# A change to a kernel

A Trainium2 kernel in raw Bass. Each change is traced through the code before it is run; then its result is given, and at the end why.

## The inputs

The reference program's inputs, by name, type and shape:

~~~text
x: float32 [16, 128, 256]
ctx_2048: float32 [16, 128, 256]
L0_xattn_Wh: float32 [2, 128, 128]
L0_xattn_wg_w: float32 [256, 256]
L0_xattn_wo_w: float32 [256, 256]
L0_xattn_gn_gamma: float32 [256]
L0_xattn_gn_beta: float32 [256]
L0_ffn_gate_w: float32 [8, 256]
L0_ffn_w_gate: float32 [8, 256, 176]
L0_ffn_w_up: float32 [8, 256, 176]
L0_ffn_w_down: float32 [8, 176, 256]
L0_ffn_shgate_w: float32 [256]
L0_ffn_shw_gate: float32 [256, 352]
L0_ffn_shw_up: float32 [256, 352]
L0_ffn_shw_down: float32 [352, 256]
L1_xattn_theta_w: float32 [64, 128]
L1_xattn_theta_b: float32 [64]
L1_xattn_phi_w: float32 [64, 128]
L1_xattn_phi_b: float32 [64]
L1_xattn_g_w: float32 [64, 128]
L1_xattn_g_b: float32 [64]
L1_xattn_ln_gamma: float32 [64, 256]
L1_xattn_ln_beta: float32 [64, 256]
L1_xattn_out_w: float32 [128, 64]
L1_xattn_out_b: float32 [128]
L1_ffn_w_gate: float32 [1024, 256]
L1_ffn_w_up: float32 [1024, 256]
L1_ffn_w_down: float32 [256, 1024]
~~~

## The kernel

This version passes the check below. Parts that the changes do not touch are left out, as marked.

~~~python
from contextlib import ExitStack
import concourse.bass as bass
from concourse import mybir
ALU = mybir.AluOpType
ACT = mybir.ActivationFunctionType
AX = mybir.AxisListType
F32 = mybir.dt.float32
F32R = mybir.dt.float32r
BF16 = mybir.dt.bfloat16
P = 128
NB = 16
D = 256
DC = D // P
HEADS, HD = 2, 128
NE, HE, HS = 8, 176, 352
HID = NE * HE + HS
NCH = -(-HID // P)
CH = [min(P, HID - P * j) for j in range(NCH)]
NROUTE = NE + 1
GT = 4
NG = NB // GT
GN = GT * P
WPACK = 2 * DC * HID + NCH * D
WSTEP = WPACK // NB
LAT = 64
INNER = 1024
IC = INNER // P
LN_EPS, GN_EPS, Q_EPS = 1e-5, 1e-3, 1e-5
ROUND = 12582912.0
assert WPACK % NB == 0
def steps(eng, count, stages, peel=0):
    deepest = max(lag for lag, _ in stages)
    def peeled(i):
        for lag, f in stages:
            if 0 <= i - lag < count:
                f((i - lag) // 2, (i - lag) % 2)
    first = max(deepest + deepest % 2 + 2, peel)
    for i in range(first):
        peeled(i)
    with eng.Fori(first // 2, count // 2) as t:
        for u in range(2):
            for lag, f in stages:
                f(t + (u - lag) // 2, (u - lag) % 2)
    for i in range(count, count + deepest):
        peeled(i)
def entry(tile, t, u):
    rest = " ".join("abc"[: len(tile.shape) - 2])
    v = tile.rearrange(f"p (t u) {rest} -> p t u {rest}", u=2)
    return v[:, bass.ds(t, 1), u].rearrange(f"p o {rest} -> p (o {rest.split()[0]}) {' '.join(rest.split()[1:])}")
class Core:
    def __init__(self, nc, stack):
        self.nc, self.stack, self.sems = nc, stack, []
    def sb(self, name, shape, dt=F32, stack=None):
        return (stack or self.stack).enter_context(self.nc.sbuf_tensor(name, shape, dt))
    def sem(self, name):
        self.sems.append(self.nc.alloc_semaphore(name=name))
        return self.sems[-1]
    def sem2(self, name):
        return [self.sem(f"{name}{u}") for u in range(2)]
    def end(self):
        self.nc.all_engine_barrier()
        self.nc.clear_and_free_semaphores(self.sems)
        self.nc.all_engine_barrier()
class Norm:
    def __init__(self, core, name, rows=P):
        self.stats = core.sb(f"{name}_stats", [rows, 2, 6])
        self.mv = core.sb(f"{name}_mv", [rows, 2, 2])
        self.ve = core.sb(f"{name}_ve", [rows, 2])
        self.rstd = core.sb(f"{name}_rstd", [rows, 2])
        self.stats_done = core.sem2(f"{name}_stats_done")
        self.mv_done = core.sem2(f"{name}_mv_done")
        self.ve_done = core.sem2(f"{name}_ve_done")
        self.rstd_done = core.sem2(f"{name}_rstd_done")
        self.h_done = core.sem2(f"{name}_h_done")
def two(ap, n=D):
    return ap[:, 0:n].rearrange("p (c n) -> p c n", c=2)
def norm_stats(dve, n, src, t, u, base=0):
    dve.bn_stats(n.stats[:, u], src).then_inc(n.stats_done[u], 1)
def stats_landed(dve, n, t, u, base=0):
    if not isinstance(t, int):
        dve.wait_ge(n.stats_done[u], t + base + 1)
def norm_aggr(dve, n, t, u, eps, base=0):
    if isinstance(t, int):
        dve.wait_ge(n.stats_done[u], t + base + 1)
    dve.bn_aggr(n.mv[:, u], n.stats[:, u]).then_inc(n.mv_done[u], 1)
    dve.wait_ge(n.mv_done[u], t + base + 1)
    dve.wait_ge(n.rstd_done[u], t + base)
    dve.tensor_scalar(n.ve[:, u:u + 1], n.mv[:, u, 1:2], eps, None, ALU.add).then_inc(n.ve_done[u], 1)
def norm_rstd(pool, n, half, t, u, base=0):
    pool.wait_ge(n.ve_done[u], t + base + 1)
    pool.tensor_tensor(n.rstd[:, u:u + 1], n.ve[:, u:u + 1], half[:, u:u + 1], ALU.pow).then_inc(n.rstd_done[u], 1)
def normalise(dve, n, out, src, t, u, base=0):
    dve.wait_ge(n.rstd_done[u], t + base + 1)
    dve.tensor_scalar(out, src, n.mv[:, u, 0:1], n.rstd[:, u:u + 1], ALU.subtract, ALU.mult).then_inc(n.h_done[u], 1)
def program(nc, a, out, upto="all"):
    with ExitStack() as stack:
        whole = Core(nc, stack)
        bank = [stack.enter_context(nc.psum_tensor(f"bank{i}", [P, 512], F32)) for i in range(8)]
# ... lines 99 to 104 left out
        if upto == "B":
            with nc.Block() as block:
                @block.sync
                def _(sp):
                    done = nc.alloc_semaphore(name="done")
                    sp.dma_start(out["x2"], x[:]).then_inc(done, 16)
                    sp.wait_ge(done, 16)
# ... lines 112 to 114 left out
def first_layers(nc, a, core, bank, x, ident, identb, half):
    sb, sem, sem2 = core.sb, core.sem, core.sem2
    h = sb("h", [P, 2, D])
    ln, gn = Norm(core, "ln"), Norm(core, "gn")
    s1 = ExitStack()
    v = sb("v", [P, NB, D], F32, s1)
# ... lines 121 to 125 left out
    h2_lo = sb("h2_lo", [P, NB, DC, P], F32R, s2)
    gates = sb("gates", [3 * NROUTE, NB, P], BF16, s2)
    spread = sb("spread", [3 * NROUTE, NCH * P], BF16, s2)
    before = sb("before", [P, NE, NE], F32, s2)
    s3 = ExitStack()
    w_raw = sb("w_raw", [P, 2, WSTEP], F32, s3)
    ctxT = sb("ctxT", [P, 2, HEADS, P], F32, s3)
    hT = sb("hT", [P, 2, DC, P], F32, s3)
    r = sb("r", [P, 2, HEADS, P], F32, s3)
    wh = sb("wh", [P, HEADS, HD], F32, s3)
    whT = sb("whT", [P, HEADS, HD], F32, s3)
    whwh = sb("whwh", [P, HEADS, HD], F32, s3)
    wg = sb("wg", [P, DC, D], F32, s3)
    wo = sb("wo", [P, DC, D], F32, s3)
    decayT = sb("decayT", [P, HEADS, P], F32, s3)
    attT = sb("attT", [P, HEADS, P], F32, s3)
    gamma = sb("gamma", [P, D], F32, s3)
    beta = sb("beta", [P, D], F32, s3)
    nmr = sb("nmr", [P, 2], F32, s3)
    router = sb("router", [P, DC, P], F32, s3)
    router_hi = sb("router_hi", [P, DC, P], F32R, s3)
    router_lo = sb("router_lo", [P, DC, P], F32R, s3)
    y = sb("y", [P, 2, D], F32, s3)
    yb = sb("yb", [P, 2, D], F32, s3)
    prod = sb("prod", [P, 2, D], F32, s3)
    prodT = sb("prodT", [P, 2, DC, P], F32, s3)
    s3.close()
    s5 = ExitStack()
    silu_g = sb("silu_g", [P, 2, GN], F32, s5)
    act_f = sb("act_f", [P, 2, GN], F32, s5)
    act_hi = sb("act_hi", [P, 2, GN], F32R, s5)
    act_lo = sb("act_lo", [P, 2, GN], F32R, s5)
    gate3 = sb("gate3", [P, NB, 3 * NROUTE], BF16, s5)
    s5.close()
    lgT = v[0:NROUTE, :, 0:P]
    lg = v[:, :, P:P + NROUTE]
    gate = v[:, :, P + 16:P + 16 + NROUTE]
    rest = v[:, :, P + 32:P + 32 + NROUTE]
    above = w[:, :, 0:NE * NE].rearrange("p b (e f) -> p b e f", e=NE)
    equal = w[:, :, NE * NE:2 * NE * NE].rearrange("p b (e f) -> p b e f", e=NE)
    rank = w[:, :, P:P + NE]
    chosen = w[:, :, P + 16:P + 16 + NROUTE]
    mine = w[:, :, P + 32:P + 32 + NE]
    middle = w[:, :, P + 48:P + 49]
    s2.close()
    s1.close()
    consts_in = sem("consts_in")
    cast_in = sem("cast_in")
    x_in = sem2("x_in")
    ctxT_in = sem2("ctxT_in")
    wraw_in = sem2("wraw_in")
    exponents = sem("exponents")
    wh_ready = sem("wh_ready")
    whwh_done = sem("whwh_done")
    hT_done = sem2("hT_done")
    hT_copied = sem2("hT_copied")
    v_done = sem2("v_done")
    v_copied = sem2("v_copied")
    r_done = sem2("r_done")
    r_copied = sem2("r_copied")
    w_done = sem2("w_done")
    w_copied = sem2("w_copied")
    scored = sem2("scored")
    whi_done = sem2("whi_done")
    wlo_done = sem2("wlo_done")
    att_masked = sem("att_masked")
    att_done = sem("att_done")
    router_split = sem("router_split")
    o_done = sem2("o_done")
    nmr_done = sem2("nmr_done")
    y_done = sem2("y_done")
    yg_done = sem2("yg_done")
    yb_done = sem2("yb_done")
    prod_done = sem2("prod_done")
    prodT_done = sem2("prodT_done")
    prodT_copied = sem2("prodT_copied")
    delta_done = sem2("delta_done")
    x1_done = sem2("x1_done")
    h2T_done = sem2("h2T_done")
    h2hi_done = sem2("h2hi_done")
    h2lo_done = sem2("h2lo_done")
    logitsT_done = sem("logitsT_done")
    logitsT_copied = sem("logitsT_copied")
    logits_done = sem("logits_done")
    routing = sem("routing")
    tanh_done = sem("tanh_done")
    gate3_done = sem("gate3_done")
    gatesT_done = sem("gatesT_done")
    gatesT_copied = sem("gatesT_copied")
    g_done = sem2("g_done")
    u_done = sem2("u_done")
    spread_done = sem2("spread_done")
    silu_done = sem2("silu_done")
    su_done = sem2("su_done")
    act_done = sem2("act_done")
    acthi_done = sem2("acthi_done")
    actlo_done = sem2("actlo_done")
    down_done = sem2("down_done")
    x2_done = sem("x2_done")
    psT, psV, psR, psW = [bank[0], bank[1]], bank[2], bank[3], bank[4]
    psS = [bank[5], bank[6]]
    psO, psPT, psD, psHT = [bank[0], bank[1]], bank[2], bank[3], [bank[4], bank[7]]
    psG, psU, psC, psY = bank[0:2], bank[2:4], bank[4:6], bank[6:8]
    def tokens(ap, g, c):
        return ap[:].rearrange("p (g b) c s -> p g b c s", g=NG)[:, bass.ds(g, 1), :, c].rearrange("p o b s -> p (o b) s")
    core.stack.callback(core.end)
    block = core.stack.enter_context(nc.Block())
    ROUTED = 12
    @block.sync
    def _(sp):
        for dst, src in ((ident, "ident"), (whT, "whT"), (wh, "wh")):
            sp.dma_start(dst[:], a[src]).then_inc(consts_in, 16)
        for dst, src in ((wg, "wg"), (decayT, "decayT"), (wo, "wo"), (gamma, "gamma"), (beta, "beta"), (router, "router"), (before, "before")):
            sp.dma_start(dst[:], a[src]).then_inc(consts_in, 16)
        def load_x(t, u):
            sp.wait_ge(x_in[u], 16 * t)
            sp.dma_start(entry(x[:], t, u), a["x"].rearrange("(t u) p d -> t u p d", u=2)[bass.ds(t, 1), u].rearrange("o p d -> p (o d)")).then_inc(x_in[u], 16)
        def load_ctxT(t, u):
            sp.wait_ge(ctxT_in[u], 16 * t)
            sp.wait_ge(scored[u], t)
            sp.dma_start(ctxT[:, u], a["ctxT"].rearrange("p (t u) h s -> p t u h s", u=2)[:, bass.ds(t, 1), u].rearrange("p o h s -> p (o h) s")).then_inc(ctxT_in[u], 16)
        steps(sp, NB, [(0, load_x), (2, load_ctxT)])
    @block.vector
    def _(dve):
        dve.wait_ge(consts_in, 10 * 16)
        dve.wait_ge(whwh_done, 1)
        dve.tensor_copy(whwh[:], two(bank[0])).then_inc(wh_ready, 1)
        def s_stats(t, u):
            dve.wait_ge(x_in[u], 16 * (t + 1))
            dve.wait_ge(ln.h_done[u], t)
            norm_stats(dve, ln, entry(x[:], t, u), t, u)
        def s_aggr(t, u):
            norm_aggr(dve, ln, t, u, LN_EPS)
        def s_h(t, u):
            stats_landed(dve, ln, t + u, 1 - u)
            dve.wait_ge(hT_done[u], t)
            normalise(dve, ln, h[:, u], entry(x[:], t, u), t, u)
        def s_w(t, u):
            dve.wait_ge(w_done[u], t + 1)
            dve.tensor_scalar(entry(w[:], t, u), psW[:, 0:D], 0.0, None, ALU.max).then_inc(w_copied[u], 1)
        steps(dve, NB, [(0, s_stats), (1, s_h), (0, s_aggr), (2, s_w)])
        for u in range(2):
            dve.wait_ge(scored[u], NB // 2)
        for k in range(HEADS):
            dve.tensor_tensor(attT[:, k], psS[k][:, 0:P], decayT[:, k], ALU.mult).then_inc(att_masked, 1)
        dve.wait_ge(att_masked, HEADS)
        dve.scalar_tensor_tensor(out=attT[:], in0=attT[:], scalar=-1.0, in1=attT[:], op0=ALU.mult, op1=ALU.max).then_inc(att_masked, 1)
        dve.wait_ge(att_masked, HEADS + 1)
        dve.tensor_scalar(attT[:], attT[:], 1.0, None, ALU.max).then_inc(att_done, 1)
        def s_h2(t, u):
            dve.wait_ge(h2T_done[u], t)
            normalise(dve, ln, h[:, u], entry(x[:], t, u), t, u, NB // 2)
        def s_prod(t, u):
            stats_landed(dve, ln, t + u - 1, 1 - u, NB // 2)
            dve.wait_ge(yb_done[u], t + 1)
            dve.wait_ge(prodT_done[u], t)
            dve.tensor_tensor(prod[:, u], y[:, u], entry(w[:], t, u), ALU.mult).then_inc(prod_done[u], 1)
        def s_x1(t, u):
            dve.wait_ge(delta_done[u], t + 1)
            dve.tensor_tensor(entry(x[:], t, u), psD[:, 0:D], entry(x[:], t, u), ALU.add).then_inc(x1_done[u], 1)
        def s_stats2(t, u):
            if isinstance(t, int):
                dve.wait_ge(x1_done[u], t + 1)
            norm_stats(dve, ln, entry(x[:], t, u), t, u, NB // 2)
        def s_lo(t, u):
            if not isinstance(t, int):
                dve.wait_ge(x1_done[u], t + 2)
            dve.wait_ge(h2hi_done[u], t + 1)
            dve.tensor_tensor(entry(h2_lo[:], t, u), two(psHT[u]), entry(h2_hi[:], t, u).bitcast(F32),
                              ALU.subtract).then_inc(h2lo_done[u], 1)
        def s_aggr2(t, u):
            norm_aggr(dve, ln, t, u, LN_EPS, NB // 2)
        def s_gstats(t, u):
            dve.wait_ge(o_done[u], t + 1)
            norm_stats(dve, gn, psO[u][:, 0:D], t, u)
        def s_nmr(t, u):
            stats_landed(dve, gn, t + u, 1 - u)
            dve.wait_ge(gn.rstd_done[u], t + 1)
            dve.wait_ge(y_done[u], t)
            dve.scalar_tensor_tensor(out=nmr[:, u:u + 1], in0=gn.mv[:, u, 0:1], scalar=-1.0, in1=gn.rstd[:, u:u + 1],
                                     op0=ALU.mult, op1=ALU.mult).then_inc(nmr_done[u], 1)
        def s_gaggr(t, u):
            norm_aggr(dve, gn, t, u, GN_EPS)
        steps(dve, NB, [(5, s_h2), (4, s_x1), (6, s_lo), (4, s_stats2), (3, s_prod), (4, s_aggr2), (0, s_gstats), (1, s_nmr), (0, s_gaggr)])
        step = [0]
        def then(op):
            step[0] += 1
            op.then_inc(routing, 1)
            dve.wait_ge(routing, step[0])
        dve.wait_ge(logits_done, 1)
        then(dve.tensor_copy(lg, bank[0][:, 0:16 * NB].rearrange("p (b e) -> p b e", b=NB)[:, :, 0:NROUTE]))
        other = lg[:, :, 0:NE].unsqueeze(2).to_broadcast([P, NB, NE, NE])
        own = lg[:, :, 0:NE].unsqueeze(3).to_broadcast([P, NB, NE, NE])
        dve.memset(chosen, 0.5).then_inc(routing, 1)
        dve.tensor_tensor(above, other, own, ALU.is_gt).then_inc(routing, 1)
        step[0] += 2
        then(dve.tensor_tensor(equal, other, own, ALU.is_equal))
        then(dve.tensor_tensor(equal, equal, before[:].unsqueeze(1).to_broadcast([P, NB, NE, NE]), ALU.mult))
        then(dve.tensor_tensor(above, above, equal, ALU.add))
        then(dve.tensor_reduce(rank, above, AX.X, ALU.add))
        then(dve.tensor_scalar(chosen[:, :, 0:NE], rank, 2.0, 0.5, ALU.is_lt, ALU.mult))
        then(dve.tensor_tensor(mine, chosen[:, :, 0:NE], lg[:, :, 0:NE], ALU.mult))
        then(dve.tensor_reduce(middle, mine, AX.X, ALU.add))
        then(dve.tensor_tensor(gate[:, :, 0:NE], lg[:, :, 0:NE], middle.to_broadcast([P, NB, NE]), ALU.subtract))
        then(dve.tensor_scalar(gate[:, :, NE:NROUTE], lg[:, :, NE:NROUTE], 0.5, None, ALU.mult))
        dve.wait_ge(tanh_done, 1)
        then(dve.scalar_tensor_tensor(out=gate, in0=gate, scalar=1.0, in1=chosen, op0=ALU.add, op1=ALU.mult))
        for q in range(3):
            part = gate3[:, :, q * NROUTE:(q + 1) * NROUTE]
            then(dve.tensor_copy(part, gate if q == 0 else rest))
            if q < 2:
                then(dve.tensor_tensor(rest, gate if q == 0 else rest, part, ALU.subtract))
        dve.sem_inc(gate3_done, 1)
        dve.wait_ge(gatesT_done, 1)
        for k in range(2):
            dve.tensor_copy(gates[:, 8 * k:8 * (k + 1)], bank[2 + k][0:3 * NROUTE, :].bitcast(BF16).rearrange("q (b s) -> q b s", b=8)).then_inc(gatesT_copied, 1)
        for u in range(2):
            dve.sem_inc(su_done[u], 1)
            dve.sem_inc(act_done[u], 1)
        dve.sem_inc(x2_done, 1)
        def weigh(g, j):
            u, n, m = j % 2, 7 * g + j // 2, CH[j]
            dve.wait_ge(silu_done[u], n + 2)
            dve.wait_ge(u_done[u], n + 1)
            dve.wait_ge(acthi_done[u], n + 1)
            dve.wait_ge(actlo_done[u], n + 1)
            dve.tensor_tensor(act_f[0:m, u], silu_g[0:m, u], psU[u][0:m, :], ALU.mult).then_inc(su_done[u], 1)
            dve.wait_ge(su_done[u], n + 2)
            dve.wait_ge(spread_done[u], n + 1)
            dve.tensor_tensor(act_f[0:m, u], act_f[0:m, u], psC[u][0:m, :], ALU.mult).then_inc(act_done[u], 1)
        with dve.Fori(0, NG) as g:
            for j in range(NCH):
                weigh(g, j)
            for u in range(2):
                dve.wait_ge(down_done[u], 7 * g + 8)
            for k in range(2):
                xs = x[:].rearrange("p (g i) d -> p g i d", g=NG)[:, bass.ds(g, 1), 2 * k:2 * k + 2].rearrange("p o i d -> p (o i d)")
                dve.tensor_tensor(xs, psY[k][:, :], xs, ALU.add).then_inc(x2_done, 1)
    @block.gpsimd
    def _(pool):
        pool.dma_start(identb[:], a["ident"]).then_inc(cast_in, 16)
        pool.dma_start(spread[:], a["spread"]).then_inc(cast_in, 16)
        pool.memset(half[:], -0.5).then_inc(exponents, 1)
        pool.wait_ge(exponents, 1)
        def s_rstd(t, u):
            norm_rstd(pool, ln, half, t, u)
        def s_wlo(t, u):
            pool.wait_ge(whi_done[u], t + 1)
            pool.tensor_tensor(entry(w_lo[:].rearrange("p (b n) -> p b n", b=NB), t, u), w_raw[:, u],
                               entry(w_hi[:].rearrange("p (b n) -> p b n", b=NB), t, u).bitcast(F32), ALU.subtract).then_inc(wlo_done[u], 1)
        steps(pool, NB, [(0, s_rstd), (2, s_wlo)])
        pool.wait_ge(router_split, 1)
        pool.tensor_tensor(router_lo[:], router[:], router_hi[:].bitcast(F32), ALU.subtract).then_inc(router_split, 1)
        def s_rstd2(t, u):
            norm_rstd(pool, ln, half, t, u, NB // 2)
        def s_affine(t, u):
            pool.wait_ge(y_done[u], t + 1)
            pool.tensor_tensor(y[:, u], y[:, u], gamma[:], ALU.mult).then_inc(yg_done[u], 1)
            pool.wait_ge(yg_done[u], t + 1)
            pool.tensor_tensor(y[:, u], y[:, u], beta[:], ALU.add).then_inc(yb_done[u], 1)
        def s_grstd(t, u):
            norm_rstd(pool, gn, half, t, u)
        steps(pool, NB, [(4, s_rstd2), (2, s_affine), (0, s_grstd)])
        for u in range(2):
            pool.sem_inc(actlo_done[u], 1)
        def low(g, j):
            u, n, m = j % 2, 7 * g + j // 2, CH[j]
            pool.wait_ge(acthi_done[u], n + 2)
            pool.tensor_tensor(act_lo[0:m, u], act_f[0:m, u], act_hi[0:m, u].bitcast(F32), ALU.subtract).then_inc(actlo_done[u], 1)
        with pool.Fori(0, NG) as g:
            for j in range(NCH):
                low(g, j)
    @block.scalar
    def _(act):
        def s_hT(t, u):
            act.wait_ge(hT_done[u], t + 1)
            act.wait_ge(w_done[u], t)
            act.activation(hT[:, u], two(psT[u]), ACT.Copy).then_inc(hT_copied[u], 1)
        def s_v(t, u):
            act.wait_ge(v_done[u], t + 1)
            act.activation(entry(v[:], t, u), psV[:, 0:D], ACT.Copy).then_inc(v_copied[u], 1)
        def s_r(t, u):
            act.wait_ge(r_done[u], t + 1)
            act.wait_ge(scored[u], t)
            act.activation(r[:, u], two(psR), ACT.Copy).then_inc(r_copied[u], 1)
        def load_wraw(t, u):
            act.wait_ge(wraw_in[u], 16 * t)
            act.wait_ge(wlo_done[u], t)
            act.dma_start(w_raw[:, u], a["wpack"].rearrange("p (t u n) -> p t u n", u=2, n=WSTEP)[:, bass.ds(t, 1), u].rearrange("p o n -> p (o n)")).then_inc(wraw_in[u], 16)
        def s_whi(t, u):
            act.wait_ge(wraw_in[u], 16 * (t + 1))
            act.activation(entry(w_hi[:].rearrange("p (b n) -> p b n", b=NB), t, u), w_raw[:, u], ACT.Copy).then_inc(whi_done[u], 1)
        steps(act, NB, [(1, s_hT), (2, s_v), (2, s_r), (0, load_wraw), (1, s_whi)])
        act.activation(router_hi[:], router[:], ACT.Copy).then_inc(router_split, 1)
        def s_h2hi(t, u):
            act.wait_ge(h2T_done[u], t + 1)
            act.activation(entry(h2_hi[:], t, u), two(psHT[u]), ACT.Copy).then_inc(h2hi_done[u], 1)
        def s_prodT(t, u):
            act.wait_ge(prodT_done[u], t + 1)
            act.wait_ge(delta_done[u], t)
            act.activation(prodT[:, u], two(psPT), ACT.Copy).then_inc(prodT_copied[u], 1)
        def s_y(t, u):
            act.wait_ge(nmr_done[u], t + 1)
            act.wait_ge(prod_done[u], t)
            act.activation(y[:, u], psO[u][:, 0:D], ACT.Identity, bias=nmr[:, u:u + 1],
                           scale=gn.rstd[:, u:u + 1]).then_inc(y_done[u], 1)
        steps(act, NB, [(5, s_h2hi), (3, s_prodT), (1, s_y)])
        for g in range(NG):
            act.wait_ge(logitsT_done, g + 1)
            act.activation(lgT[:, GT * g:GT * (g + 1)], bank[5 + g % 2][0:NROUTE, :].rearrange("q (b s) -> q b s", b=GT), ACT.Copy).then_inc(logitsT_copied, 1)
        act.wait_ge(routing, ROUTED)
        act.activation(gate, gate, ACT.Tanh).then_inc(tanh_done, 1)
        for u in range(2):
            act.sem_inc(silu_done[u], 1)
            act.sem_inc(acthi_done[u], 1)
        def silu(g, j):
            u, n, m = j % 2, 7 * g + j // 2, CH[j]
            act.wait_ge(g_done[u], n + 1)
            act.wait_ge(su_done[u], n + 1)
            act.activation(silu_g[0:m, u], psG[u][0:m, :], ACT.Silu).then_inc(silu_done[u], 1)
        def high(g, j):
            u, n, m = j % 2, 7 * g + j // 2, CH[j]
            act.wait_ge(act_done[u], n + 2)
            act.wait_ge(down_done[u], n + 1)
            act.activation(act_hi[0:m, u], act_f[0:m, u], ACT.Copy).then_inc(acthi_done[u], 1)
        with act.Fori(0, NG) as g:
            for j in range(NCH):
                silu(g, j)
                if j:
                    high(g, j - 1)
            high(g, NCH - 1)
    @block.tensor
    def _(pe):
        pe.wait_ge(consts_in, 10 * 16)
        for k in range(HEADS):
            mm = pe.matmul(bank[0][:, k * P:(k + 1) * P], whT[:, k], whT[:, k], start=True, stop=True)
        mm.then_inc(whwh_done, 1)
        pe.wait_ge(wh_ready, 1)
        def s_T(t, u):
            pe.wait_ge(ln.h_done[u], t + 1)
            pe.wait_ge(hT_copied[u], t)
            for c in range(DC):
                mm = pe.transpose(psT[u][:, c * P:(c + 1) * P], h[:, u, c * P:(c + 1) * P], ident[:])
            mm.then_inc(hT_done[u], 1)
        def s_main(t, u):
            pe.wait_ge(ctxT_in[u], 16 * (t + 1))
            pe.wait_ge(v_copied[1 - u], t + u)
            for k in range(HEADS):
                mm = pe.matmul(psV[:, k * P:(k + 1) * P], ctxT[:, u, k], wh[:, k], start=True, stop=True)
            mm.then_inc(v_done[u], 1)
            pe.wait_ge(hT_copied[u], t + 1)
            pe.wait_ge(r_copied[1 - u], t + u)
            for k in range(HEADS):
                mm = pe.matmul(psR[:, k * P:(k + 1) * P], whwh[:, k], hT[:, u, k], start=True, stop=True)
            mm.then_inc(r_done[u], 1)
            pe.wait_ge(w_copied[1 - u], t + u)
            for c in range(DC):
                mm = pe.matmul(psW[:, 0:D], hT[:, u, c], wg[:, c], start=(c == 0), stop=(c == DC - 1))
            mm.then_inc(w_done[u], 1)
            pe.wait_ge(r_copied[u], t + 1)
            first = isinstance(t, int) and t == 0 and u == 0
            last = isinstance(t, int) and t == NB // 2 - 1 and u == 1
            for k in range(HEADS):
                mm = pe.matmul(psS[k][:, 0:P], ctxT[:, u, k], r[:, u, k], start=first, stop=last, skip_group_check=True)
            mm.then_inc(scored[u], 1)
        steps(pe, NB, [(1, s_T), (2, s_main)], peel=4)
        def s_h2T(t, u):
            pe.wait_ge(ln.h_done[u], t + NB // 2 + 1)
            pe.wait_ge(h2lo_done[u], t)
            for c in range(DC):
                mm = pe.transpose(psHT[u][:, c * P:(c + 1) * P], h[:, u, c * P:(c + 1) * P], ident[:])
            mm.then_inc(h2T_done[u], 1)
        def s_wo(t, u):
            pe.wait_ge(prodT_copied[u], t + 1)
            pe.wait_ge(x1_done[1 - u], t + u)
            for c in range(DC):
                mm = pe.matmul(psD[:, 0:D], prodT[:, u, c], wo[:, c], start=(c == 0), stop=(c == DC - 1))
            mm.then_inc(delta_done[u], 1)
        def s_pT(t, u):
            pe.wait_ge(prod_done[u], t + 1)
            pe.wait_ge(prodT_copied[1 - u], t + u)
            for c in range(DC):
                mm = pe.transpose(psPT[:, c * P:(c + 1) * P], prod[:, u, c * P:(c + 1) * P], ident[:])
            mm.then_inc(prodT_done[u], 1)
        def s_o(t, u):
            pe.wait_ge(y_done[u], t)
            for k in range(HEADS):
                mm = pe.matmul(psO[u][:, k * HD:(k + 1) * HD], attT[:, k], entry(v[:], t, u)[:, k * HD:(k + 1) * HD],
                               start=True, stop=True)
            mm.then_inc(o_done[u], 1)
        for u in range(2):
            pe.wait_ge(v_copied[u], NB // 2)
            pe.wait_ge(w_copied[u], NB // 2)
        pe.wait_ge(att_done, 1)
        steps(pe, NB, [(5, s_h2T), (4, s_wo), (3, s_pT), (0, s_o)])
        pe.wait_ge(router_split, 2)
        for u in range(2):
            pe.wait_ge(h2lo_done[u], NB // 2)
        for g in range(NG):
            if g >= 2:
                pe.wait_ge(logitsT_copied, g - 1)
            n = 0
            for c in range(DC):
                for wt, xt in ((router_hi, h2_hi), (router_hi, h2_lo), (router_lo, h2_hi)):
                    mm = pe.matmul(bank[5 + g % 2][:, :], wt[:, c], xt[:, GT * g:GT * (g + 1), c], start=(n == 0), stop=(n == 5))
                    n += 1
            mm.then_inc(logitsT_done, 1)
        pe.wait_ge(logitsT_copied, NG)
        for b in range(NB):
            mm = pe.transpose(bank[0][:, 16 * b:16 * b + NROUTE], lgT[:, b], ident[0:NROUTE, 0:NROUTE])
        mm.then_inc(logits_done, 1)
        pe.wait_ge(gate3_done, 1)
        pe.wait_ge(cast_in, 32)
        for b in range(NB):
            mm = pe.transpose(bank[2 + b // 8][0:3 * NROUTE, :].bitcast(BF16)[:, (b % 8) * P:(b % 8 + 1) * P], gate3[:, b], identb[:])
        mm.then_inc(gatesT_done, 1)
        pe.wait_ge(gatesT_copied, 2)
        for u in range(2):
            pe.sem_inc(down_done[u], 1)
        def up(g, j):
            u, n, m = j % 2, 7 * g + j // 2, CH[j]
            pe.wait_ge(act_done[u], n + 1)
            for ps, base, free, done in ((psG, 0, silu_done, g_done), (psU, DC * HID, su_done, u_done)):
                pe.wait_ge(free[u], n + 1)
                i = 0
                for c in range(DC):
                    cols = base + c * HID + j * P
                    for wt, xt in ((w_hi, h2_hi), (w_hi, h2_lo), (w_lo, h2_hi)):
                        mm = pe.matmul(ps[u][0:m, :], wt[:, cols:cols + m], tokens(xt, g, c), start=(i == 0), stop=(i == 5))
                        i += 1
                mm.then_inc(done[u], 1)
            pe.matmul(psC[u][0:m, :], spread[:, j * P:j * P + m], gates[:].rearrange("q (g b) s -> q g (b s)", g=NG)[:, bass.ds(g, 1)].rearrange("q o n -> q (o n)"),
                      start=True, stop=True).then_inc(spread_done[u], 1)
        def down(g, j):
            u, n, m = j % 2, 7 * g + j // 2, CH[j]
            pe.wait_ge(actlo_done[u], n + 2)
            if j == 0:
                pe.wait_ge(x2_done, 2 * g + 1)
            cols = 2 * DC * HID + j * D
            for i in range(GT):
                for q, (at, wt) in enumerate(((act_hi, w_hi), (act_hi, w_lo), (act_lo, w_hi))):
                    mm = pe.matmul(psY[i // 2][:, (i % 2) * D:(i % 2 + 1) * D], at[0:m, u, i * P:(i + 1) * P], wt[0:m, cols:cols + D],
                                   start=(j == 0 and q == 0 and i % 2 == 0), stop=(j == NCH - 1 and q == 2 and i % 2 == 1),
                                   skip_group_check=True)
            mm.then_inc(down_done[u], 1)
        with pe.Fori(0, NG) as g:
            for j in range(NCH):
                up(g, j)
                if j:
                    down(g, j - 1)
            down(g, NCH - 1)
def last_layers(nc, a, out, core, bank, x, ident, identb, half):
    sb, sem, sem2 = core.sb, core.sem, core.sem2
    h = sb("h_late", [P, 2, D])
    ln = Norm(core, "ln_late")
    lnq = Norm(core, "ln_quant")
    thetaw, phiw, gw = (sb(n, [P, LAT], F32) for n in ("thetaw", "phiw", "gw"))
    outw = sb("outw", [LAT, P], F32)
    thetab, phib, gb = (sb(n, [LAT, 1], F32) for n in ("thetab", "phib", "gb"))
    outb = sb("outb", [P, 1], F32)
    lngamma, lnbeta = (sb(n, [LAT, D], F32) for n in ("lngamma", "lnbeta"))
    mean64 = sb("mean64", [LAT, P], F32)
    phi = sb("phi", [LAT, 2, D], F32)
    theta = sb("theta", [LAT, 2, D], F32)
    gx = sb("gx", [P, 2, 2, LAT], F32)
    negmax = sb("negmax", [P, 2, 2], F32)
    prob = sb("prob", [P, 2, 2, D], F32)
    probsum = sb("probsum", [P, 2, 2], F32)
    probinv = sb("probinv", [P, 2, 2], F32)
    probT = sb("probT", [P, 2, 2, D], F32)
    tx = sb("tx", [LAT, 2, D], F32)
    tstats = sb("tstats", [LAT, 2, 6], F32)
    tmv = sb("tmv", [LAT, 2, 2], F32)
    tall = sb("tall", [LAT, 2, 2], F32)
    tneg = sb("tneg", [LAT, 2], F32)
    tve = sb("tve", [LAT, 2], F32)
    trstd = sb("trstd", [LAT, 2], F32)
    ty = sb("ty", [LAT, 2, D], F32)
    th = sb("th", [LAT, 2, D], F32)
    xc = sb("xc", [P, 2, D], F32)
    hmax = sb("hmax", [P, 2, 4], F32)
    yscale = sb("yscale", [P, 2, 2], F32)
    qf = sb("qf", [P, 2, D], F32)
    xq = sb("xq", [P, 2, D], BF16)
    xqT = sb("xqT", [P, 2, DC, P], BF16)
    silu2 = sb("silu2", [P, 2, INNER], F32)
    gu = sb("gu", [P, 2, INNER], F32)
    gus = sb("gus", [P, 2, 5], F32)
    oscale = sb("oscale", [P, 2], F32)
    hq = sb("hq", [P, 2, INNER], BF16)
    hqT = sb("hqT", [P, 2, IC, P], BF16)
    x4 = sb("x4", [P, 2, D], F32)
    ones = sb("ones", [P, P], F32)
    roundc = sb("roundc", [P, 1], F32)
    ctxn = sb("ctxn", [P, NB, D], F32)
    wraw2 = [sb(f"wraw2{i}", [P, 2048], F32) for i in range(3)]
    wq = [sb(f"wq{i}", [P, 2048], BF16) for i in range(3)]
    wabs = sb("wabs", [P, 4], F32)
    wscale = sb("wscale", [P, 4], F32)
    winv = sb("winv", [P, 4], F32)
    late_in = sem("late_in")
    late_set = sem("late_set")
    wabs_done = sem("wabs_done")
    wtotal_done = sem("wtotal_done")
    winv_done = sem("winv_done")
    wrounded = sem("wrounded")
    wclipped = sem("wclipped")
    wq_done = sem("wq_done")
    proj_done = sem2("proj_done")
    gx_psum = sem2("gx_psum")
    proj_copied = sem2("proj_copied")
    gx_copied = sem2("gx_copied")
    score_done = sem2("score_done")
    max_done = sem2("max_done")
    exp_done = sem2("exp_done")
    inv_done = sem2("inv_done")
    prob_done = sem2("prob_done")
    probT_done = sem2("probT_done")
    probT_copied = sem2("probT_copied")
    pv_done = sem2("pv_done")
    tx_done = sem2("tx_done")
    tstats_done = sem2("tstats_done")
    tstep = sem2("tstep")
    tmean_done = sem2("tmean_done")
    tve_done = sem2("tve_done")
    trstd_done = sem2("trstd_done")
    ty_done = sem2("ty_done")
    th_done = sem2("th_done")
    out_done = sem2("out_done")
    xc_done = sem2("xc_done")
    x3_done = sem2("x3_done")
    hmax_done = sem2("hmax_done")
    qscale_done = sem2("qscale_done")
    qf_done = sem2("qf_done")
    xq_done = sem2("xq_done")
# ... lines 661 to 677 left out
    LATE_IN = 14 * 16
# ... lines 679 to 681 left out
    def _(sp):
# ... lines 683 to 691 left out
        def store(t, u):
            sp.wait_ge(x4_done[u], t + 1)
            sp.dma_start(out.rearrange("(t u) p d -> t u p d", u=2)[bass.ds(t, 1), u].rearrange("o p d -> p (o d)"), x4[:, u]).then_inc(stored[u], 16)
        steps(sp, NB, [(0, store)])
        for u in range(2):
            sp.wait_ge(stored[u], 16 * NB // 2)
    @block.vector
    def _(dve):
# ... lines 700 to 704 left out
        def c_stats(t, u):
            norm_stats(dve, ln, entry(x[:], t, u), t, u)
        def c_h(t, u):
            stats_landed(dve, ln, t + u, 1 - u)
            dve.wait_ge(gx_psum[u], t)
            normalise(dve, ln, h[:, u], entry(x[:], t, u), t, u)
        def c_aggr(t, u):
            norm_aggr(dve, ln, t, u, LN_EPS)
        def c_max(t, u):
            dve.wait_ge(score_done[u], t + 1)
            dve.wait_ge(exp_done[u], t)
            dve.tensor_reduce(negmax[:, u], two(psScore[u], 512), AX.X, ALU.max, negate=True).then_inc(max_done[u], 1)
        def c_prob(t, u):
            dve.wait_ge(exp_done[u], t + 1)
            dve.reciprocal(probinv[:, u], probsum[:, u]).then_inc(inv_done[u], 1)
            dve.wait_ge(inv_done[u], t + 1)
            for k in range(2):
                op = dve.tensor_scalar(prob[:, u, k], prob[:, u, k], probinv[:, u, k:k + 1], None, ALU.mult)
            op.then_inc(prob_done[u], 1)
        def c_gx(t, u):
            dve.wait_ge(gx_psum[u], t + 1)
            if not (isinstance(t, int) and t == NB // 2 - 1 and u == 1):
                dve.wait_ge(gx_psum[1 - u], t + u + 1)
            dve.wait_ge(pv_done[u], t)
            dve.tensor_copy(gx[:, u], two(psGx[:, u * 2 * LAT:(u + 1) * 2 * LAT], 2 * LAT)).then_inc(gx_copied[u], 1)
        def c_tstats(t, u):
            dve.wait_ge(tx_done[u], t + 1)
            dve.bn_stats(tstats[:, u], tx[:, u]).then_inc(tstats_done[u], 1)
        def c_var(t, u):
            if not isinstance(t, int):
                dve.wait_ge(tstats_done[1 - u], t + u + 1)
            dve.wait_ge(tmean_done[u], t + 1)
            dve.tensor_copy(tall[:, u], psMean[0:LAT, 0:2]).then_inc(tstep[u], 1)
            dve.wait_ge(tstep[u], 4 * t + 3)
            dve.scalar_tensor_tensor(out=tneg[:, u:u + 1], in0=tall[:, u, 0:1], scalar=tall[:, u, 0:1], in1=tall[:, u, 1:2],
                                     op0=ALU.mult, op1=ALU.subtract).then_inc(tstep[u], 1)
            dve.wait_ge(tstep[u], 4 * t + 4)
            dve.tensor_scalar(tve[:, u:u + 1], tneg[:, u:u + 1], -1.0, LN_EPS, ALU.mult, ALU.add).then_inc(tve_done[u], 1)
        def c_taggr(t, u):
            if isinstance(t, int):
                dve.wait_ge(tstats_done[u], t + 1)
            dve.bn_aggr(tmv[:, u], tstats[:, u]).then_inc(tstep[u], 1)
            dve.wait_ge(tstep[u], 4 * t + 1)
            dve.scalar_tensor_tensor(out=tmv[:, u, 1:2], in0=tmv[:, u, 0:1], scalar=tmv[:, u, 0:1], in1=tmv[:, u, 1:2],
                                     op0=ALU.mult, op1=ALU.add).then_inc(tstep[u], 1)
        def c_x3(t, u):
            dve.wait_ge(out_done[u], t + 1)
            dve.wait_ge(xc_done[u], t + 1)
            dve.scalar_tensor_tensor(out=entry(x[:], t, u), in0=psOut[:, 0:D], scalar=outb[:, 0:1], in1=xc[:, u],
                                     op0=ALU.add, op1=ALU.add).then_inc(x3_done[u], 1)
        def c_y(t, u):
            dve.wait_ge(th_done[u], t)
            dve.scalar_tensor_tensor(out=ty[:, u], in0=tx[:, u], scalar=tall[:, u, 0:1], in1=lngamma[:],
                                     op0=ALU.subtract, op1=ALU.mult).then_inc(ty_done[u], 1)
            dve.wait_ge(ty_done[u], 2 * t + 1)
            dve.wait_ge(trstd_done[u], t + 1)
            dve.scalar_tensor_tensor(out=ty[:, u], in0=ty[:, u], scalar=trstd[:, u:u + 1], in1=lnbeta[:],
                                     op0=ALU.mult, op1=ALU.add).then_inc(ty_done[u], 1)
        steps(dve, NB, [(3, c_gx), (0, c_stats), (1, c_h), (0, c_aggr), (2, c_max), (3, c_prob), (4, c_tstats), (5, c_var),
                        (4, c_taggr), (6, c_x3), (5, c_y)])
        dve.wait_ge(late_set, 4)
# ... lines 766 to 776 left out
        def d_stats(t, u):
            norm_stats(dve, lnq, entry(x[:], t, u), t, u)
        def d_h(t, u):
            stats_landed(dve, lnq, t + u, 1 - u)
            normalise(dve, lnq, h[:, u], entry(x[:], t, u), t, u)
        def d_aggr(t, u):
            norm_aggr(dve, lnq, t, u, LN_EPS)
# ... lines 784 to 816 left out
        def d_hq(t, u):
            dve.wait_ge(guround_done[u], t + 1)
            dve.wait_ge(hqT_done[u], t)
            dve.tensor_scalar(hq[:, u], silu2[:, u], ROUND, None, ALU.subtract).then_inc(hq_done[u], 1)
        def d_x4(t, u):
            dve.wait_ge(down2_done[u], t + 1)
            dve.wait_ge(stored[u], 16 * t)
            dve.scalar_tensor_tensor(out=x4[:, u], in0=psDown[:, 0:D], scalar=oscale[:, u:u + 1], in1=entry(x[:], t, u),
                                     op0=ALU.mult, op1=ALU.add).then_inc(x4_done[u], 1)
        steps(dve, NB, [(0, d_stats), (1, d_h), (0, d_aggr), (1, d_quant), (4, d_x4), (3, d_hq), (2, d_gu)])
    @block.gpsimd
    def _(pool):
        pool.wait_ge(late_in, LATE_IN)
        def c_rstd(t, u):
            norm_rstd(pool, ln, half, t, u)
        def c_xc(t, u):
            pool.wait_ge(x3_done[u], t)
            pool.tensor_tensor(xc[:, u], entry(x[:], t, u), entry(ctxn[:], t, u), ALU.add).then_inc(xc_done[u], 1)
        def c_trstd(t, u):
            pool.wait_ge(tve_done[u], t + 1)
            pool.tensor_tensor(trstd[:, u:u + 1], tve[:, u:u + 1], half[0:LAT, u:u + 1], ALU.pow).then_inc(trstd_done[u], 1)
        steps(pool, NB, [(0, c_rstd), (4, c_xc), (5, c_trstd)])
        def d_rstd(t, u):
            norm_rstd(pool, lnq, half, t, u)
        steps(pool, NB, [(0, d_rstd)])
    @block.scalar
    def _(act):
        act.wait_ge(late_in, LATE_IN)
        def c_proj(t, u):
            act.wait_ge(proj_done[u], t + 1)
            act.wait_ge(score_done[u], t)
            act.activation(phi[:, u], psProj[0:LAT, 0:D], ACT.Identity, bias=phib[:, 0:1])
            act.activation(theta[:, u], psProj[0:LAT, D:2 * D], ACT.Identity, bias=thetab[:, 0:1]).then_inc(proj_copied[u], 1)
        def c_exp(t, u):
            act.wait_ge(max_done[u], t + 1)
            act.wait_ge(probT_done[u], t)
            act.wait_ge(inv_done[u], t)
            for k in range(2):
                op = act.activation(prob[:, u, k], psScore[u][:, k * D:(k + 1) * D], ACT.Exp, bias=negmax[:, u, k:k + 1],
                                    accum_out=probsum[:, u, k:k + 1])
            op.then_inc(exp_done[u], 1)
        def c_probT(t, u):
            act.wait_ge(probT_done[u], t + 1)
            act.wait_ge(pv_done[u], t)
            act.activation(probT[:, u], two(psProbT, 512), ACT.Copy).then_inc(probT_copied[u], 1)
        def c_tx(t, u):
            act.wait_ge(pv_done[u], t + 1)
            act.wait_ge(ty_done[u], 2 * t)
            act.wait_ge(tstats_done[u], t)
            act.activation(tx[:, u], psTx[0:LAT, 0:D], ACT.Identity, bias=gb[:, 0:1]).then_inc(tx_done[u], 1)
        def c_th(t, u):
            act.wait_ge(ty_done[u], 2 * t + 2)
            act.wait_ge(out_done[u], t)
            act.activation(th[:, u], ty[:, u], ACT.Relu).then_inc(th_done[u], 1)
        steps(act, NB, [(1, c_proj), (2, c_exp), (3, c_probT), (4, c_tx), (5, c_th)])
        act.wait_ge(winv_done, 2)
        act.wait_ge(late_set, 4)
        for i in range(3):
            act.activation(wraw2[i][:], wraw2[i][:], ACT.Identity, bias=roundc[:, 0:1], scale=winv[:, i:i + 1]).then_inc(wrounded, 1)
        def d_xqT(t, u):
            act.wait_ge(xqT_done[u], t + 1)
            act.wait_ge(up_done[u], t)
            act.activation(xqT[:, u], psXq[:].bitcast(BF16)[:, 0:D].rearrange("p (c n) -> p c n", c=DC), ACT.Copy).then_inc(xqT_copied[u], 1)
        def d_silu(t, u):
            act.wait_ge(hq_done[u], t)
            for k in range(2):
                act.wait_ge(gate_done[u], 2 * t + k + 1)
                if k == 0:
                    act.wait_ge(qscale_done[u], t + 1)
                act.activation(silu2[:, u, k * 512:(k + 1) * 512], psGate[k][:, :], ACT.Silu, scale=yscale[:, u, 0:1]).then_inc(silu2_done[u], 1)
        def d_round(t, u):
            act.wait_ge(guscale_done[u], 5 * t + 5)
            act.activation(silu2[:, u], gu[:, u], ACT.Identity, bias=roundc[:, 0:1], scale=gus[:, u, 4:5]).then_inc(guround_done[u], 1)
        def d_hqT(t, u):
            act.wait_ge(hqT_done[u], t + 1)
            act.wait_ge(down2_done[u], t)
            act.activation(hqT[:, u], psHq[:].bitcast(BF16).rearrange("p (c n) -> p c n", c=IC), ACT.Copy).then_inc(hqT_copied[u], 1)
        steps(act, NB, [(1, d_xqT), (3, d_round), (3, d_hqT), (2, d_silu)])
    @block.tensor
    def _(pe):
        pe.wait_ge(late_in, LATE_IN)
        pe.wait_ge(late_set, 4)
        def c_proj(t, u):
            pe.wait_ge(proj_copied[1 - u], t + u)
            pe.matmul(psProj[0:LAT, D:2 * D], thetaw[:], entry(ctxn[:], t, u), start=True, stop=True)
            pe.wait_ge(ln.h_done[u], t + 1)
            pe.matmul(psProj[0:LAT, 0:D], phiw[:], h[:, u], start=True, stop=True).then_inc(proj_done[u], 1)
            pe.wait_ge(gx_copied[u], t)
            for k in range(2):
                mm = pe.matmul(psGx[:, (2 * u + k) * LAT:(2 * u + k + 1) * LAT], h[:, u, k * P:(k + 1) * P], gw[:], start=True, stop=True)
            mm.then_inc(gx_psum[u], 1)
        def c_score(t, u):
            pe.wait_ge(proj_copied[u], t + 1)
            pe.wait_ge(exp_done[u], t)
            for k in range(2):
                mm = pe.matmul(psScore[u][:, k * D:(k + 1) * D], theta[:, u, k * P:(k + 1) * P], phi[:, u], start=True, stop=True)
            mm.then_inc(score_done[u], 1)
        def c_probT(t, u):
            pe.wait_ge(prob_done[u], t + 1)
            pe.wait_ge(probT_copied[1 - u], t + u)
            for sh in range(2):
                for th_ in range(2):
                    mm = pe.transpose(psProbT[:, sh * D + th_ * P:sh * D + (th_ + 1) * P], prob[:, u, th_, sh * P:(sh + 1) * P], ident[:])
            mm.then_inc(probT_done[u], 1)
        def c_pv(t, u):
            pe.wait_ge(probT_copied[u], t + 1)
            pe.wait_ge(gx_copied[u], t + 1)
            pe.wait_ge(tx_done[1 - u], t + u)
            for k in range(2):
                mm = pe.matmul(psTx[0:LAT, 0:D], gx[:, u, k], probT[:, u, k], start=(k == 0), stop=(k == 1))
            mm.then_inc(pv_done[u], 1)
        def c_mean(t, u):
            pe.wait_ge(tstep[u], 4 * t + 2)
            pe.wait_ge(tve_done[1 - u], t + u)
            pe.matmul(psMean[:, 0:2], mean64[:], tmv[:, u], start=True, stop=True).then_inc(tmean_done[u], 1)
        def c_out(t, u):
            pe.wait_ge(th_done[u], t + 1)
            pe.wait_ge(x3_done[1 - u], t + u)
            pe.matmul(psOut[:, 0:D], outw[:], th[:, u], start=True, stop=True).then_inc(out_done[u], 1)
        steps(pe, NB, [(1, c_proj), (2, c_score), (3, c_probT), (4, c_pv), (5, c_mean), (6, c_out)])
        pe.wait_ge(wabs_done, 3)
        pe.wait_ge(x3_done[1], NB // 2)
        pe.matmul(psDown[:, 0:4], ones[:], wabs[:], start=True, stop=True).then_inc(wtotal_done, 1)
        pe.wait_ge(wq_done, 3)
        def d_xqT(t, u):
            pe.wait_ge(xq_done[u], t + 1)
            pe.wait_ge(xqT_copied[1 - u], t + u)
            for c in range(DC):
                mm = pe.transpose(psXq[:].bitcast(BF16)[:, c * P:(c + 1) * P], xq[:, u, c * P:(c + 1) * P], identb[:])
            mm.then_inc(xqT_done[u], 1)
        def d_up(t, u):
            pe.wait_ge(xqT_copied[u], t + 1)
            for i, (ps, done, free) in enumerate(((psGate, gate_done, silu2_done), (psUp, up_done, gu_done))):
                pe.wait_ge(free[1 - u], 2 * (t + u))
                for k in range(2):
                    for c in range(DC):
                        mm = pe.matmul(ps[k][:, :], xqT[:, u, c], wq[i][:, c * INNER + k * 512:c * INNER + (k + 1) * 512],
                                       start=(c == 0), stop=(c == DC - 1))
                    if i == 0 or k == 1:
                        mm.then_inc(done[u], 1)
        def d_hqT(t, u):
            pe.wait_ge(hq_done[u], t + 1)
            pe.wait_ge(hqT_copied[1 - u], t + u)
            for c in range(IC):
                mm = pe.transpose(psHq[:].bitcast(BF16)[:, c * P:(c + 1) * P], hq[:, u, c * P:(c + 1) * P], identb[:])
            mm.then_inc(hqT_done[u], 1)
        def d_down(t, u):
            pe.wait_ge(hqT_copied[u], t + 1)
            pe.wait_ge(x4_done[1 - u], t + u)
            for c in range(IC):
                mm = pe.matmul(psDown[:, 0:D], hqT[:, u, c], wq[2][:, c * D:(c + 1) * D], start=(c == 0), stop=(c == IC - 1))
            mm.then_inc(down2_done[u], 1)
        steps(pe, NB, [(1, d_xqT), (2, d_up), (3, d_hqT), (3, d_down)])
def kernel(x, ctx_2048, L0_xattn_Wh, L0_xattn_wg_w, L0_xattn_wo_w, L0_xattn_gn_gamma, L0_xattn_gn_beta,
           L0_ffn_gate_w, L0_ffn_w_gate, L0_ffn_w_up, L0_ffn_w_down, L0_ffn_shgate_w, L0_ffn_shw_gate,
# ... lines 972 to 979 left out
    def rows(m):
        return c(m.reshape(-1, P, m.shape[1]).transpose(1, 0, 2))
    def side(experts, shared):
        return np.concatenate([arr(experts).transpose(1, 0, 2).reshape(D, -1), arr(shared)], 1)
# ... lines 984 to 1004 left out
    aps = {k: nc.dram_tensor(f"in_{k}", m.shape, mybir.dt.from_np(m.dtype), kind="ExternalInput").ap() for k, m in arrays.items()}
    out = nc.dram_tensor("out", (NB, P, D), F32, kind="ExternalOutput").ap()
# ... lines 1007 to 1019 left out
    before = np.broadcast_to(np.tril(np.ones((NE, NE), np.float32), -1), (P, NE, NE))
# ... lines 1021 to 1027 left out
~~~

## The check

Each version is built for the chip and then run in the instruction-level simulator with its race detector on. The run must end, and the outputs must be finite and agree with the reference within bounds. A version can fail by a data race, a semaphore race, a deadlock, NaN or inf, wrong values, a read of memory that it has not written, or a refusal by the build. The simulator fills memory that was never written with NaN and refuses most reads of bytes that still belong to an earlier tile. The race detector takes semaphore waits and drains, with what follows from them, as order. Queue order serves between TensorE's matmuls and transposes, except in the row-tile case below; on another engine it does not order a compute instruction's write after an earlier compute instruction's read, whatever the distance. It also counts as data races, when nothing orders them, two engines on one PSUM bank and 32-partition quadrant, reads included; two matmuls from different row tiles of one tiling mode into one bank and quadrant; and two Pool instructions in which different Q7 cores both read or both write the same 16 partitions, the cores being counted from each operand's start partition. A wait on an engine's compute instruction covers its earlier compute instructions. Most reads of SBUF or PSUM bytes last written under another tensor's name are refused, padding included.

## Change 1, to the kernel above

~~~diff
--- before.py
+++ after.py
@@ -373,7 +373,7 @@
             pool.wait_ge(whi_done[u], t + 1)
             pool.tensor_tensor(entry(w_lo[:].rearrange("p (b n) -> p b n", b=NB), t, u), w_raw[:, u],
                                entry(w_hi[:].rearrange("p (b n) -> p b n", b=NB), t, u).bitcast(F32), ALU.subtract).then_inc(wlo_done[u], 1)
-        steps(pool, NB, [(0, s_rstd), (2, s_wlo)])
+        steps(pool, NB, [(2, s_wlo), (0, s_rstd)])
         pool.wait_ge(router_split, 1)
         pool.tensor_tensor(router_lo[:], router[:], router_hi[:].bitcast(F32), ALU.subtract).then_inc(router_split, 1)
         def s_rstd2(t, u):
@@ -415,7 +415,7 @@
         def s_whi(t, u):
             act.wait_ge(wraw_in[u], 16 * (t + 1))
             act.activation(entry(w_hi[:].rearrange("p (b n) -> p b n", b=NB), t, u), w_raw[:, u], ACT.Copy).then_inc(whi_done[u], 1)
-        steps(act, NB, [(1, s_hT), (2, s_v), (2, s_r), (0, load_wraw), (1, s_whi)])
+        steps(act, NB, [(1, s_whi), (2, s_r), (0, s_v), (1, s_hT), (0, load_wraw)])
         act.activation(router_hi[:], router[:], ACT.Copy).then_inc(router_split, 1)
         def s_h2hi(t, u):
             act.wait_ge(h2T_done[u], t + 1)
@@ -467,28 +467,31 @@
             for c in range(DC):
                 mm = pe.transpose(psT[u][:, c * P:(c + 1) * P], h[:, u, c * P:(c + 1) * P], ident[:])
             mm.then_inc(hT_done[u], 1)
-        def s_main(t, u):
+        def s_v(t, u):
             pe.wait_ge(ctxT_in[u], 16 * (t + 1))
             pe.wait_ge(v_copied[1 - u], t + u)
             for k in range(HEADS):
                 mm = pe.matmul(psV[:, k * P:(k + 1) * P], ctxT[:, u, k], wh[:, k], start=True, stop=True)
             mm.then_inc(v_done[u], 1)
+        def s_r(t, u):
             pe.wait_ge(hT_copied[u], t + 1)
             pe.wait_ge(r_copied[1 - u], t + u)
             for k in range(HEADS):
                 mm = pe.matmul(psR[:, k * P:(k + 1) * P], whwh[:, k], hT[:, u, k], start=True, stop=True)
             mm.then_inc(r_done[u], 1)
+        def s_w(t, u):
             pe.wait_ge(w_copied[1 - u], t + u)
             for c in range(DC):
                 mm = pe.matmul(psW[:, 0:D], hT[:, u, c], wg[:, c], start=(c == 0), stop=(c == DC - 1))
             mm.then_inc(w_done[u], 1)
+        def s_score(t, u):
             pe.wait_ge(r_copied[u], t + 1)
             first = isinstance(t, int) and t == 0 and u == 0
             last = isinstance(t, int) and t == NB // 2 - 1 and u == 1
             for k in range(HEADS):
                 mm = pe.matmul(psS[k][:, 0:P], ctxT[:, u, k], r[:, u, k], start=first, stop=last, skip_group_check=True)
             mm.then_inc(scored[u], 1)
-        steps(pe, NB, [(1, s_T), (2, s_main)], peel=4)
+        steps(pe, NB, [(0, s_v), (1, s_T), (2, s_w), (1, s_r), (2, s_score)], peel=4)
         def s_h2T(t, u):
             pe.wait_ge(ln.h_done[u], t + NB // 2 + 1)
             pe.wait_ge(h2lo_done[u], t)
~~~

### Trace

1. Hunks in diff order.
   - Pool: `steps` order becomes `s_wlo` (lag 2), then `s_rstd` (lag 0). It touches w_lo, w_raw, wlo_done, ln.rstd.
   - ACT: the order becomes whi(1), r(2), v(0), hT(1), load_wraw(0). The lag of `s_v` drops from 2 to 0. It touches v, hT, r, w_raw, w_hi and banks 0/1, 2, 3.
   - PE: `s_main` (lag 2) is split into `s_v` (0), `s_w` (2), `s_r` (1), `s_score` (2), with `s_T` (1) second. It touches psV, psR, psW, psS, ctxT, hT, r and their semaphores. `peel=4` stays.

2. Pool. At i=2 the calls are wlo(tile 0), then rstd(tile 2). `s_wlo` waits `whi_done[0] >= 1`, posted by ACT at its i=1 after `wraw_in[0] >= 16`, from load 0 at ACT i=0. Can wlo first starve the norm? whi(0) needs only that load, and the ACT calls ahead of it at i=0 are v(0) and the load. v(0) needs PE v(0), which needs ctxT tile 0 and consts. This closes for the first trip.

3. ACT, i=0: v(0), load_wraw(0). i=1: whi(0), v(1), hT(0), load_wraw(1). i=2: whi(1), r(0), v(2), hT(1), load_wraw(2). v(1) waits `v_done[1] >= 1`; hT(0) waits `hT_done[0] >= 1`. Each copy still waits on its own producer, so early copying cannot read an unwritten bank.

4. PE, i=0: v(0). i=1: v(1), T(0), r(0). i=2: v(2), T(1), w(0), r(1), score(0). Has `s_w` lost the wait on hT? The line `pe.wait_ge(hT_copied[u], t + 1)` is now only in `s_r`. r(0) runs at i=1 and w(0) at i=2, so the wait has already been passed on the same queue. Middle trip i=8: r(6) ran at i=7, w(6) follows. Closed.

5. Can hT[u] be overwritten early? `s_hT` waits `act.wait_ge(w_done[u], t)`. For tile 2 that is `w_done[0] >= 1`, and w(0) follows r(0) on PE. A wait on w(0) covers the earlier matmul. Closed. The r buffer is guarded by `act.wait_ge(scored[u], t)`, psR by `r_copied[1 - u]`, and psV by `v_copied[1 - u]`. These still match: v(1) waits `v_copied[0] >= 1`, and r(1) waits `r_copied[0] >= 1`, which ACT posts at i=2 before v(2).

6. ctxT has two slots: `[P, 2, HEADS, P]`. Its load on SP is guarded by `sp.wait_ge(scored[u], t)`. Its readers are `s_v` and `s_score`, now two iterations apart. Can v(2) receive its tile while score(0) is pending? v(2) is `s_v(1, 0)` and waits `pe.wait_ge(ctxT_in[u], 16 * (t + 1))`, so `ctxT_in[0] >= 32`. The only increments are from `load_ctxT`: (0,0) gives 16, and (1,0) gives the next 16. Load (1,0) first waits `scored[0] >= 1`. The only increment of `scored[0]` is `mm.then_inc(scored[u], 1)` in `s_score`, whose first call for u=0 is `s_score(0, 0)`.

7. Position of that call: `peeled(2)` walks the stage list in order, so v(2) is emitted first and score(0) last. The PE sequencer stands at the wait of v(2). The ability of PE to pull weight loads ahead, per the Trainium skill's TensorE page, keeps matmuls in program order, so score(0) cannot run first. The cycle is: PE v(2) waits for SP load ctxT(2), which waits for PE score(0), queued behind v(2). No other engine increments `scored` or `ctxT_in`. The cycle does not depend on timing.

8. Check of the old order: `s_main(0)` at i=2 did v, r, w and score of tile 0 before `s_main(2)` at i=4, so `scored[0]` was 1 before `ctxT_in[0] >= 32` was demanded. That confirms the cycle comes from the lag 0 of `s_v` against the lag 2 of `s_score`.

9. Anything sooner? Before the stall PE touches bank 2 (v0, v1), bank 0 (T0) and bank 3 (r0). T(0) into bank 0 follows `pe.wait_ge(wh_ready, 1)`, after the DVE copy of whwh. hT(0) reads bank 0 after `hT_done[0]`. r(0) reads hT[0] after `hT_copied[0] >= 1`, and whwh after `wh_ready`. w_raw[0] is reloaded only after `wlo_done[0] >= 1`. No race appears in this prefix. No tensor or operand shape changed, so the build has nothing new to refuse on those grounds.

10. Forecast: PE, SP and then ACT (at v(2)), with DVE and Pool behind them, stop at the third PE iteration. The hang is certain on every schedule, and no earlier fault was found.

Verdict before the run: it deadlocks (chance of passing: 2 in 100).

### Result

The version deadlocked.

~~~text
DeadlockException: Deadlock detected!
simulate(): machine quiescent with 8 timeline(s) still parked — deadlock:
  Core 0: PE waits for SP, SP waits for PE.
  The program has branches, so an instruction said to be still to come may never run.
  Core 0: PE is stuck at I-1356 (EventSemaphore, just before kernel.py:474): ctxT_in0 (Sem124) is 16 and must be >= 32. SP I-105 (DMACopy, kernel.py:246) would add 16, but comes 1 instruction after I-4333, where SP is stuck; 1 more instruction would add to it.
  Core 0: SP is stuck at I-4333 (FusedRegOps, just before kernel.py:246): scored0 (Sem147) is 0 and must be >= 1. PE I-1372 (Matmult, kernel.py:492) would add 1, but comes 12 instructions after I-1356, where PE is stuck; 2 more instructions would add to it.
  Core 0: DVE is stuck at I-169 (TensorScalarPtr, kernel.py:265): w_done0 (Sem143) is 0 and must be >= 1. PE I-1365 (Matmult, kernel.py:485) would add 1, but comes 7 instructions after I-1356, where PE is stuck; 2 more instructions would add to it.
  Core 0: ACT is stuck at I-998 (Activation, kernel.py:406): v_done0 (Sem135) is 1 and must be >= 2. PE I-1358 (Matmult, kernel.py:474) would add 1, but comes 2 instructions after I-1356, where PE is stuck; 1 more instruction would add to it.
  Core 0: PL is stuck at I-805 (TensorTensor, kernel.py:91): ln_ve_done1 (Sem105) is 1 and must be >= 2. DVE I-180 (TensorScalarPtr, kernel.py:88) would add 1, but comes 7 instructions after I-169, where DVE is stuck; 6 more instructions would add to it.
~~~

## Trying a fix

Steps 6 and 7 found it: I-1356 is v(2), waiting at 16 for `ctxT_in0` to reach 32; SP I-4333 waits for `scored0`, still 0, raised only by score(0), I-1372, queued 12 instructions behind I-1356 of three that would add ones.

~~~diff
--- before.py
+++ after.py
@@ -492,5 +492,5 @@
                 mm = pe.matmul(psS[k][:, 0:P], ctxT[:, u, k], r[:, u, k], start=first, stop=last, skip_group_check=True)
             mm.then_inc(scored[u], 1)
-        steps(pe, NB, [(0, s_v), (1, s_T), (2, s_w), (1, s_r), (2, s_score)], peel=4)
+        steps(pe, NB, [(2, s_score), (0, s_v), (1, s_T), (2, s_w), (1, s_r)], peel=4)
         def s_h2T(t, u):
             pe.wait_ge(ln.h_done[u], t + NB // 2 + 1)
~~~

At i=2 score(0) precedes v(2). It needs only r(0), issued at i=1 and copied by ACT before its v(2), so the ctxT slot is released. Putting `s_v` last instead would make r(1) wait for hT(1), behind ACT's v(2). Every lag stays; `s_w` still follows its tile's r. In the drain w(15) now follows score(15), but DVE waits for `w_done` itself. An unseen alias or semaphore race is the remaining risk. Chance of passing: 92 in 100.

The patched version passed the check.

The pass confirms that issuing score(0) before v(2) breaks the cycle. The patched version was not run on a chip. The patch cures the fault and keeps every lag; it gives up only the place of `s_score` behind `s_v`, `s_T`, `s_w` and `s_r` in an iteration. No other printed list needs mending. The cause's "raised only by score(0)" is false: the message says of `scored0` that "2 more instructions would add to it". score(0) is the first of the three.

## Why change 1 failed

A wait can be met only by an increment that does not stand behind it on the same queue, directly or through another engine's queue. The waits and each queue's program order in the code give this rule. In the first kernel `s_main` held v and score of one tile together, so score(0) at i=2 preceded v(2) at i=4.

A chip would hang too. The Trainium skill's page on debugging hangs lists unsatisfiable waits as a cause, and its TensorE page keeps matmuls in program order.

The trace in hindsight. The forecast of the change was right, and steps 6 and 7 decided it. Step 8 recounts the old order rightly, score(0) at i=2 and v(2) at i=4, but lays the cycle to lag 0 against lag 2 alone. The patched version keeps both lags and passes, so the list order within the iteration counts as well, as step 7 has it.

The result bears out step 10's list of parked engines: ACT stands at v(2), and DVE and Pool are parked behind. Step 9's claim that no race comes earlier agrees with the run, which reported the deadlock and no race. No deciding step rested on left-out lines.

To carry over. When one stage is split and its parts get different lags, take each slot that an early part needs refilled and check that the late part which frees it is issued on the same queue before the early part's wait. With two slots, compare tile i's early part with tile i-2's late part, list order within the iteration included.
